# Filling the constant-one rows of the key stack by a DMA from a new DRAM input instead of a VectorE memset

A Trainium2 kernel in raw Bass, reviewed for correctness before it was run.

## The reference

~~~python
import numpy as np
import jax
import jax.numpy as jnp
def _softmax(x, axis=-1):
    return jax.nn.softmax(x, axis=axis)
def _gelu(x):
    return jax.nn.gelu(x, approximate=True)
def _silu(x):
    return jax.nn.silu(x)
def _sigmoid(x):
    return jax.nn.sigmoid(x)
def _layernorm(x, axis=-1, eps=1e-05):
    m = jnp.mean(x, axis=axis, keepdims=True)
    v = jnp.var(x, axis=axis, keepdims=True)
    return (x - m) / jnp.sqrt(v + eps)
def _scatter_add(tgt, idx, src, axis=0):
    return tgt.at[idx].add(src)
def _segment_sum(src, seg, n):
    return jax.ops.segment_sum(src, seg, n)
kernel_name = 'mk_sandwich_d1_jaxref_r8_cb19c7'
def setup_inputs(seed: int=0):
    np.random.seed(seed)
    _w = jnp.asarray
    def _L0_attn_setup():
        import jax, jax.numpy as jnp
        import numpy as np
        B, N, D_IN = (2, 256, 256)
        D_OUT, N_HEADS = (256, 16)
        D_HEAD = D_OUT // N_HEADS
        D_C_KV, D_C_Q = (64, 256)
        SCALE = D_HEAD ** 0.5
        key = jax.random.key(seed)
        ks = jax.random.split(key, 8)
        s = 0.02
        return {'x': jax.random.normal(ks[0], (B, N, D_IN), dtype=jnp.float32), 'W_DQ': jax.random.normal(ks[1], (D_C_Q, D_IN), dtype=jnp.float32) * s, 'W_UQ': jax.random.normal(ks[2], (D_OUT, D_C_Q), dtype=jnp.float32) * s, 'W_DKV': jax.random.normal(ks[3], (D_C_KV, D_IN), dtype=jnp.float32) * s, 'W_UK': jax.random.normal(ks[4], (D_OUT, D_C_KV), dtype=jnp.float32) * s, 'W_UV': jax.random.normal(ks[5], (D_OUT, D_C_KV), dtype=jnp.float32) * s, 'W_O': jax.random.normal(ks[6], (D_IN, D_OUT), dtype=jnp.float32) * s, 'b_O': jax.random.normal(ks[7], (D_IN,), dtype=jnp.float32) * s}
    _L0_attn_in = _L0_attn_setup()
    def _L0_ffn_setup():
        import jax, jax.numpy as jnp
        import numpy as np
        HIDDEN = 256
        INTER = 1024
        SCALE = 64.0
        def fwht(x):
            orig_shape = x.shape
            n = orig_shape[-1]
            x = x.reshape(-1, n)
            h = 1
            while h < n:
                x = x.reshape(-1, n // (2 * h), 2, h)
                a, b = (x[:, :, 0, :], x[:, :, 1, :])
                x = jnp.stack([a + b, a - b], axis=2).reshape(-1, n)
                h *= 2
            return (x / jnp.sqrt(jnp.asarray(n, x.dtype))).reshape(orig_shape)
        key = jax.random.key(seed)
        ks = jax.random.split(key, 8)
        inp = jax.random.normal(ks[0], (4, 256, HIDDEN), dtype=jnp.float32)
        SU_ug = jnp.where(jax.random.bernoulli(ks[1], 0.5, (HIDDEN,)), 1.0, -1.0).astype(jnp.float32)
        SU_dp = jnp.where(jax.random.bernoulli(ks[2], 0.5, (INTER,)), 1.0, -1.0).astype(jnp.float32)
        Wscale_ug = jax.random.uniform(ks[3], (2 * INTER,), jnp.float32, 0.5, 1.5)
        Wscale_dp = jax.random.uniform(ks[4], (HIDDEN,), jnp.float32, 0.5, 1.5)
        W_up = jax.random.normal(ks[5], (INTER, HIDDEN), dtype=jnp.float32) * 0.02
        W_gate = jax.random.normal(ks[6], (INTER, HIDDEN), dtype=jnp.float32) * 0.02
        W_down = jax.random.normal(ks[7], (HIDDEN, INTER), dtype=jnp.float32) * 0.02
        return {'input': inp, 'SU_ug': SU_ug, 'SU_dp': SU_dp, 'Wscale_ug': Wscale_ug, 'Wscale_dp': Wscale_dp, 'W_up': W_up, 'W_gate': W_gate, 'W_down': W_down}
    _L0_ffn_in = _L0_ffn_setup()
    _d = {'L0_attn_x': _L0_attn_in['x'], 'L0_attn_W_DQ': _L0_attn_in['W_DQ'], 'L0_attn_W_UQ': _L0_attn_in['W_UQ'], 'L0_attn_W_DKV': _L0_attn_in['W_DKV'], 'L0_attn_W_UK': _L0_attn_in['W_UK'], 'L0_attn_W_UV': _L0_attn_in['W_UV'], 'L0_attn_W_O': _L0_attn_in['W_O'], 'L0_attn_b_O': _L0_attn_in['b_O'], 'L0_ffn_SU_ug': _L0_ffn_in['SU_ug'], 'L0_ffn_SU_dp': _L0_ffn_in['SU_dp'], 'L0_ffn_Wscale_ug': _L0_ffn_in['Wscale_ug'], 'L0_ffn_Wscale_dp': _L0_ffn_in['Wscale_dp'], 'L0_ffn_W_up': _L0_ffn_in['W_up'], 'L0_ffn_W_gate': _L0_ffn_in['W_gate'], 'L0_ffn_W_down': _L0_ffn_in['W_down']}
    _x0 = _d['L0_attn_x']
    _d['L0_attn_x'] = jax.random.normal(jax.random.fold_in(jax.random.key(seed), 1), (4, 1024, 256), dtype=_x0.dtype)
    del _x0
    return _d
def reference(L0_attn_x, L0_attn_W_DQ, L0_attn_W_UQ, L0_attn_W_DKV, L0_attn_W_UK, L0_attn_W_UV, L0_attn_W_O, L0_attn_b_O, L0_ffn_SU_ug, L0_ffn_SU_dp, L0_ffn_Wscale_ug, L0_ffn_Wscale_dp, L0_ffn_W_up, L0_ffn_W_gate, L0_ffn_W_down):
    def _L0_attn_ref(x, W_DQ, W_UQ, W_DKV, W_UK, W_UV, W_O, b_O):
        import jax, jax.numpy as jnp
        import numpy as np
        B, N, D_IN = (2, 256, 256)
        D_OUT, N_HEADS = (256, 16)
        D_HEAD = D_OUT // N_HEADS
        D_C_KV, D_C_Q = (64, 256)
        SCALE = D_HEAD ** 0.5
        Bc, Nc, _ = x.shape
        c_q = jnp.einsum('bnc,qc->bnq', x, W_DQ)
        q = jnp.einsum('bnq,dq->bnd', c_q, W_UQ)
        c_kv = jnp.einsum('bnc,kc->bnk', x, W_DKV)
        k = jnp.einsum('bnk,dk->bnd', c_kv, W_UK)
        v = jnp.einsum('bnk,dk->bnd', c_kv, W_UV)
        q = q.reshape(Bc, Nc, N_HEADS, D_HEAD).transpose(0, 2, 1, 3)
        k = k.reshape(Bc, Nc, N_HEADS, D_HEAD).transpose(0, 2, 1, 3)
        v = v.reshape(Bc, Nc, N_HEADS, D_HEAD).transpose(0, 2, 1, 3)
        scores = jnp.einsum('bhqd,bhkd->bhqk', q, k) / SCALE
        causal = jnp.tril(jnp.ones((Nc, Nc), dtype=bool))
        scores = jnp.where(causal, scores, -jnp.inf)
        attn = jax.nn.softmax(scores, axis=-1)
        ctx = jnp.einsum('bhqk,bhkd->bhqd', attn, v)
        ctx = ctx.transpose(0, 2, 1, 3).reshape(Bc, Nc, D_OUT)
        return jnp.einsum('bnd,cd->bnc', ctx, W_O) + b_O
    def _L0_ffn_ref(input, SU_ug, SU_dp, Wscale_ug, Wscale_dp, W_up, W_gate, W_down):
        import jax, jax.numpy as jnp
        import numpy as np
        HIDDEN = 256
        INTER = 1024
        SCALE = 64.0
        def fwht(x):
            orig_shape = x.shape
            n = orig_shape[-1]
            x = x.reshape(-1, n)
            h = 1
            while h < n:
                x = x.reshape(-1, n // (2 * h), 2, h)
                a, b = (x[:, :, 0, :], x[:, :, 1, :])
                x = jnp.stack([a + b, a - b], axis=2).reshape(-1, n)
                h *= 2
            return (x / jnp.sqrt(jnp.asarray(n, x.dtype))).reshape(orig_shape)
        n = SU_ug.shape[0]
        x = input.reshape(-1, n)
        x = fwht(x * SU_ug) / SCALE
        x_up = x @ W_up.T * (Wscale_ug[:INTER] * SCALE)
        x_gate = x @ W_gate.T * (Wscale_ug[INTER:] * SCALE)
        x = jax.nn.silu(x_gate) * x_up
        x = fwht(x * SU_dp) / SCALE
        x = x @ W_down.T * (Wscale_dp * SCALE)
        return x.reshape(input.shape)
    x = L0_attn_x
    x = x + _layernorm(_L0_attn_ref(_layernorm(x, axis=-1), L0_attn_W_DQ, L0_attn_W_UQ, L0_attn_W_DKV, L0_attn_W_UK, L0_attn_W_UV, L0_attn_W_O, L0_attn_b_O), axis=-1)
    x = x + _layernorm(_L0_ffn_ref(_layernorm(x, axis=-1), L0_ffn_SU_ug, L0_ffn_SU_dp, L0_ffn_Wscale_ug, L0_ffn_Wscale_dp, L0_ffn_W_up, L0_ffn_W_gate, L0_ffn_W_down), axis=-1)
    return x
_drawn_inputs = setup_inputs
def setup_inputs(seed=0):
    import zlib
    import numpy as np
    out = dict(_drawn_inputs(seed))
    spreads = {}
    factors = {'L0_attn_W_DQ': 8.0, 'L0_attn_W_UQ': 8.0, 'L0_attn_W_UK': 8.0}
    for name, (base, spread) in spreads.items():
        noise = np.random.default_rng([zlib.crc32(name.encode()), seed]).standard_normal(out[name].shape)
        drawn = base * np.exp(spread * noise) if base else spread * noise
        out[name] = jnp.asarray(drawn.astype(out[name].dtype))
    for name, factor in factors.items():
        out[name] = (out[name] * factor).astype(out[name].dtype)
    return out
~~~

## The kernel before

This version passed the check below.

Parts that the change does not touch are left out, as marked.

~~~python
from contextlib import ExitStack
import concourse.bass as bass
from concourse import mybir
P = 128
B, N, D = 4, 1024, 256
H, DH = 16, 16
CKV = 64
J = 1024
TT = N // P
CH = 512
NCH = N // CH
TC = CH // P
DT = D // P
JT = J // P
QUAD = 4
QUADS = H // QUAD
VW = DH + 1
FOLDS = (DT * 2 * J // CH, JT // 2)
STRIPS = [(0, 0), (0, 1), (0, 2), (1, 0), (1, 1), (2, 0)]
KS = len(STRIPS) * DH
KM = KS + 3
SA_END, PROJECT_START = 0.70, 0.72
ROOT_STEPS = {"ln1": 2, "lna": 4, "lnx": 4, "lnf": 4}
AHEAD = 98
PARTS = 4
LAST_KEYS = (3, 4)
KEY_TILES = [0, 7, 1, 6, 2, 5, 3, 4]
EPS = 1e-5
MASKED = -3.0e38
F32 = mybir.dt.float32
BF16 = mybir.dt.bfloat16
ALU = mybir.AluOpType
ACT = mybir.ActivationFunctionType
AX_X = mybir.AxisListType.X
# ... lines 35 to 88 left out
LATENCY = 140
DMA_TIME = {"mt": 4000, "stack": 14000}
class Merge:
# ... lines 92 to 112 left out
    def emit(self, step):
        kind, now = step[0], self.starts(step)
        pe, others = work(step)
        if kind in RING:
            self.free["PE"] = now = now + pe
        for engine, time in others:
            self.free[engine] = now = max(self.free[engine], now + LATENCY) + time
# ... lines 120 to 155 left out
def weight(step):
    pe, others = work(step)
    return pe + sum(time for _, time in others)
def place_of(kt):
    return KEY_TILES.index(kt)
# ... lines 161 to 217 left out
RING = {"st": "S", "sa": "X", "mt": "X", "xt": "X", "q": "X", "ckv": "X", "v": "X", "k": "X",
# ... lines 219 to 229 left out
            for step in schedule(segment):
                if step[0] == "pv":
                    slot, step = f"V{step[3]}", ("pv", step[1], step[3])
                    if (segment, step) in self.place:
                        continue
                elif step[0] in ("gu", "dn") and step[3]:
                    continue
                elif step[0] in RING:
                    ring = RING[step[0]]
                    slot = f"{ring}{turn[ring] % 2}"
                    turn[ring] += 1
                else:
                    continue
                if step[0] in ("gu", "dn"):
                    step = step[:3]
                self.place[segment, step] = slot, count.get(slot, 0)
                count[slot] = count.get(slot, 0) + 1
            self.count[segment] = count
    def of(self, segment, b, *step):
        slot, before = self.place[segment, step]
        if segment != "first":
            before = self.count["first"].get(slot, 0) + before + b * self.count["body"].get(slot, 0)
        return slot, before
LINKS = {"ln1": 1, "mt": 2, "ct": 1, "wo": 1, "gu": 1, "dn": 1}
def links_of(step):
    return (0, 2, 0)[step[2]] if step[0] == "ln2" else LINKS.get(step[0], 0)
class Links:
    def __init__(self):
        self.total = {s: sum(links_of(step) for step in schedule(s) if ends(step))
                      for s in ("first", "body", "last")}
        self.now = 0
    def start(self, segment, b):
        assert segment == "first" or self.now == self.total[self.segment]
        self.segment, self.now = segment, 0
        self.base = 0 if segment == "first" else self.total["first"] + b * self.total["body"]
    def count(self):
        self.now += 1
        return self.base + self.now
def wait_past(engine, semaphore, count):
    if not (isinstance(count, int) and count == 0):
        engine.wait_ge(semaphore, count)
def layer(nc, x, w_dq, w_uq_t, w_dkv_t, w_uk_t, w_uv_t, w_o_t, b_o, su_ug, su_dp, wscale_ug,
          wscale_dp, w_up_t, w_gate_t, w_down_t, hadamard, identity, causal, out):
    turns = PsumTurns()
    links = Links()
    x_tiles = x.rearrange("b (t p) d -> b p t d", p=P)
    out_tiles = out.rearrange("b (t p) d -> b t p d", p=P)
    q_scratch = nc.dram_tensor("q_scratch", [3, H, DH, N], BF16, kind="Internal")
    k_scratch = nc.dram_tensor("k_scratch", [3, H, DH, N], BF16, kind="Internal")
    with ExitStack() as ctx:
        def sb(name, shape, dt=F32):
            return ctx.enter_context(nc.sbuf_tensor(name, shape, dt))
        def sem(name):
            return ctx.enter_context(nc.semaphore(name))
        psum = {}
        for ring, width in (("S", 2 * CH), ("V", CH), ("X", CH)):
            for i in range(2):
                psum[f"{ring}{i}"] = ctx.enter_context(nc.psum_tensor(f"psum_{ring}{i}", [P, width], F32))
        ident = sb("ident", [P, P])
        hada = sb("hada", [P, P])
        mask = sb("mask", [P, CH], BF16)
        wq = sb("wq", [P, DT, D])
        wdkv = sb("wdkv", [P, DT, P])
        wuk = sb("wuk", [P, D])
        wuv = sb("wuv", [P, D])
        wo = sb("wo", [P, DT, D])
        bo = sb("bo", [P, D])
        wug = sb("wug", [P, DT, 2 * J])
        wd = sb("wd", [P, JT, D])
        signs_ug = sb("signs_ug", [P, DT])
        signs_dp = sb("signs_dp", [P, JT])
        xa = sb("xa", [P, TT, D])
        xr = sb("xr", [P, TT, D])
        xT = sb("xT", [P, DT, N])
        ckvT = sb("ckvT", [P, N])
        parts = sb("parts", [P, 3, DT, N], BF16)
        rest = sb("rest", [P, 2, CH])
        q_stack = sb("q_stack", [P, H, N], BF16)
        k_stack = sb("k_stack", [P, H, N], BF16)
        v_ones = sb("v_ones", [P, TT, H * VW + 16])
        probs = sb("probs", [P, 2, QUAD, N])
        ctx_raw = sb("ctx_raw", [P, QUADS, N])
        ctx_n = sb("ctx_n", [P, 2, D])
        ctx_nT = sb("ctx_nT", [P, 2, D])
        row_max = sb("row_max", [P, QUAD, TT])
        row_max0 = sb("row_max0", [P, QUAD, TT - TC])
        max_rest = sb("max_rest", [QUAD * TT, P])
        max_parts = sb("max_parts", [QUAD * TT, 3, P], BF16)
        rden = sb("rden", [P, 2, H])
        norms = ("ln1", "lna", "lnx", "lnf")
        stats = {k: sb(f"stats_{k}", [P, TT, 6]) for k in norms}
        mv = {k: sb(f"mv_{k}", [P, TT, 2]) for k in norms}
        rstd = {k: sb(f"rstd_{k}", [P, TT]) for k in norms}
        var_eps = {k: sb(f"var_eps_{k}", [P, TT]) for k in norms}
        shift = {k: sb(f"shift_{k}", [P, TT]) for k in norms[1:]}
        scaled_mean = sb("scaled_mean", [P, TT])
        minus_half = sb("minus_half", [P, TT])
        zeros = sb("zeros", [P, TT])
        hT = [probs[:, i].rearrange("p h n -> p (h n)").rearrange("p (j n) -> p j n", j=JT) for i in range(2)]
        y = probs[:, 1, 0:2, :].rearrange("p a n -> p (a n)").rearrange("p (t d) -> p t d", d=D)
        spare = parts[:].rearrange("p s c n -> p (s c n)").bitcast(F32)
        tanh_g = spare[:, 0:2 * CH].rearrange("p (i n) -> p i n", i=2)
        gated = spare[:, 2 * CH:4 * CH].rearrange("p (i n) -> p i n", i=2)
        ffn_raw = spare[:, 4 * CH:5 * CH].rearrange("p (i n) -> p i n", i=2)
        ffn_n = spare[:, 5 * CH:6 * CH].rearrange("p (i n) -> p i n", i=2)
        w_raw = probs[:, 0].rearrange("p h n -> p (h n)").rearrange("p (c j) -> p c j", c=DT)
        w_mix = probs[:, 1].rearrange("p h n -> p (h n)").rearrange("p (c j) -> p c j", c=DT)
        d_mix = [ctx_raw[:, 2 * i:2 * i + 2, :].rearrange("p a n -> p (a n)") for i in range(2)]
        scale_ug = xr[:].rearrange("p t d -> p (t d)")
        scale_dp = ctx_nT[:, 0]
        w_dq_sb = q_stack[:, 0, :].bitcast(F32).rearrange("p (t c) -> p t c", t=DT)
        w_uq_sb = q_stack[:, 1, :].bitcast(F32).rearrange("p (t c) -> p t c", t=DT)
        psum_filled = {s: sem(f"psum_filled_{s}") for s in psum}
        psum_taken = {s: sem(f"psum_taken_{s}") for s in psum}
        proj_loaded = sem("proj_loaded")
        ffn_loaded = sem("ffn_loaded")
        xa_loaded = sem("xa_loaded")
        xr_loaded = sem("xr_loaded")
        out_stored = sem("out_stored")
        pads_ready = sem("pads_ready")
        ones_ready = sem("ones_ready")
        w_mixed = sem("w_mixed")
        folded = sem("folded")
        ln1_stats = sem("ln1_stats")
        root_steps = {k: sem(f"root_steps_{k}") for k in norms}
        xn_ready = sem("xn_ready")
        part0_ready = sem("part0_ready")
        part1_ready = sem("part1_ready")
        part2_ready = sem("part2_ready")
        parts_stored = sem("parts_stored")
        stacks_loaded = sem("stacks_loaded")
        row_max_ready = sem("row_max_ready")
        max_parts_ready = sem("max_parts_ready")
        max_loaded = sem("max_loaded")
        masked = sem("masked")
        ln2_stats = sem("ln2_stats")
        x2n_ready = sem("x2n_ready")
        tanh_ready = sem("tanh_ready")
        ln3_stats = sem("ln3_stats")
        ffn_ready = sem("ffn_ready")
        out_ready = sem("out_ready")
        dve_done = sem("dve_done")
        started = sem("started")
        block = ctx.enter_context(nc.Block())
        def segments(engine, emit):
            emit("first", -1)
            with engine.Fori(0, B - 1) as b:
                emit("body", b)
            emit("last", B - 1)
        def wait_apart(engine, semaphore, count):
            if not isinstance(count, int):
                engine.compute_val(count)
            engine.wait_ge(started, 1)
            engine.wait_ge(semaphore, count)
        def chunk(ch):
            return slice(CH * ch, CH * (ch + 1))
        @block.sync
        def _(sp):
            sp.dma_start(xa[:], x_tiles[0]).then_inc(xa_loaded, 16)
            sp.dma_start(w_dq_sb, w_dq.rearrange("(t p) c -> p t c", p=P)).then_inc(proj_loaded, 16)
            sp.dma_start(w_uq_sb, w_uq_t.rearrange("(t p) c -> p t c", p=P)).then_inc(proj_loaded, 16)
            sp.dma_start(ident[:], identity).then_inc(proj_loaded, 16)
            sp.wait_ge(pads_ready, 1)
            sp.dma_start(wdkv[:, :, 0:CKV], w_dkv_t.rearrange("(t p) c -> p t c", p=P)).then_inc(proj_loaded, 16)
            sp.dma_start(wuk[0:CKV, :], w_uk_t).then_inc(proj_loaded, 16)
            sp.dma_start(wuv[0:CKV, :], w_uv_t).then_inc(proj_loaded, 16)
            for dst, src in (
                (w_raw[:, :, 0:J], w_up_t.rearrange("(t p) j -> p t j", p=P)),
                (w_raw[:, :, J:2 * J], w_gate_t.rearrange("(t p) j -> p t j", p=P)),
                (d_mix[0].rearrange("p (t c) -> p t c", c=D), w_down_t.rearrange("(t p) c -> p t c", p=P)),
                (hada[:], hadamard), (mask[:], causal),
                (signs_ug[:], su_ug),
                (signs_dp[:], su_dp),
                (scale_ug, wscale_ug.partition_broadcast(P)), (scale_dp, wscale_dp.partition_broadcast(P)),
                (bo[:], b_o.partition_broadcast(P)), (wo[:], w_o_t.rearrange("(t p) c -> p t c", p=P)),
            ):
                sp.dma_start(dst, src).then_inc(ffn_loaded, 16)
            def store_parts(i, which):
                scratch = (q_scratch, k_scratch)[which]
                wait_apart(sp, part2_ready, 8 * i + 4 * which + 4)
                if not (isinstance(i, int) and i == 0):
                    wait_apart(sp, stacks_loaded, 16 * 12 * i)
                for s in range(3):
                    sp.dma_start(scratch[s].rearrange("(t h) p n -> (h p) t n", t=DT), parts[:, s])\
                      .then_inc(parts_stored, 16)
            def load_stacks(i):
                for which, stack, scratch in ((0, q_stack, q_scratch), (1, k_stack, k_scratch)):
                    sp.wait_ge(parts_stored, 48 * (2 * i + which + 1))
                    for s, pair in enumerate(STRIPS):
                        sp.dma_start(stack[DH * s:DH * (s + 1)], scratch[pair[which]].rearrange("h p n -> p h n"))\
                          .then_inc(stacks_loaded, 16)
            def emit(segment, b):
                for step in results(segment):
                    kind = step[0]
                    if kind in ("q", "k") and step[1:] == (DT - 1, NCH - 1):
                        store_parts(b + 1, 0 if kind == "q" else 1)
                    if kind == "stack":
                        if segment == "body":
                            slot, before = turns.of(segment, b, "st", QUADS - 1, KEY_TILES[-1], QUAD - 1)
                            wait_apart(sp, psum_filled[slot], before + 1)
                        load_stacks(b + 1)
                    if kind == "mt":
                        _, ahead, quad = step
                        sp.wait_ge(max_parts_ready, QUADS * (b + ahead) + quad + 1)
                        for j in range(3):
                            row = q_stack[KS + j:KS + j + 1, QUAD * quad:QUAD * (quad + 1), :]
                            sp.dma_start(row.rearrange("o h (t n) -> o (h t) n", n=P), max_parts[:, j, :])\
                              .then_inc(max_loaded, 16)
                    if step == ("st", 0, 0, 0) and segment == "body":
                        slot, before = turns.of(segment, b, *step)
                        wait_apart(sp, psum_filled[slot], before + 1)
                        sp.dma_start(xa[:], x_tiles[b + 1]).then_inc(xa_loaded, 16)
                    if kind == "fin":
                        t = TC * step[1] + step[2]
                        wait_apart(sp, out_ready, b * TT + t + 1)
                        sp.dma_start(out_tiles[b, t], xr[:, t, :]).then_inc(out_stored, 16)
                if segment == "first":
                    sp.wait_ge(folded, FOLDS[0])
                    sp.dma_start(xr[:], x_tiles[0]).then_inc(xr_loaded, 16)
                if segment == "body":
                    wait_apart(sp, out_stored, 16 * TT * (b + 1))
                    sp.dma_start(xr[:], x_tiles[b + 1]).then_inc(xr_loaded, 16)
            segments(sp, emit)
            sp.wait_ge(out_stored, 16 * TT * B)
        @block.gpsimd
        def _(pool):
# ... lines 456 to 528 left out
        def _(act):
# ... lines 530 to 608 left out
            segments(act, emit)
        @block.vector
        def _(dve):
            def moments(key, tile, source):
                return nc.vector.bn_stats(stats[key][:, tile, :], source)
            def aggregate(key, tile):
                return nc.vector.bn_aggr(mv[key][:, tile, :], stats[key][:, tile, :])
            def normalise(dst, source, key, t):
                return nc.vector.tensor_scalar(dst, source, mv[key][:, t, 0:1], rstd[key][:, t:t + 1],
                                               ALU.subtract, ALU.mult)
            def emit(segment, b):
                links.start(segment, b)
                splits = 0
                for step in results(segment):
# ... lines 623 to 630 left out
                    if kind == "sa":
                        _, _, quad, h, qt, k0, keys = step
                        if k0 + keys < (qt + 1) * P:
                            nc.vector.tensor_reduce(row_max0[:, h, qt - TC:qt - TC + 1], src[:, 0:keys], AX_X, ALU.max)\
                              .then_inc(psum_taken[slot], 1)
                        else:
                            nc.vector.tensor_tensor_reduce(src[:, 0:keys], src[:, 0:keys], mask[:, CH - keys:CH],
                                                           1.0, MASKED, ALU.add, ALU.max,
                                                           row_max[:, h, qt:qt + 1]).then_inc(psum_taken[slot], 1)
                            last_piece = slot, before
                    if kind == "mt":
                        _, ahead, quad = step
                        dve.wait_ge(psum_taken[last_piece[0]], last_piece[1] + 1)
                        nc.vector.tensor_tensor(row_max[:, :, TC:TT], row_max[:, :, TC:TT], row_max0[:], ALU.max)\
                          .then_inc(row_max_ready, 1)
                        dve.wait_ge(psum_filled[slot], before + 1)
                        wait_past(dve, max_loaded, 48 * (QUADS * (b + ahead) + quad))
                        done = links.count()
                        nc.vector.tensor_scalar(max_parts[:, 0, :], src[0:QUAD * TT, 0:P], -1.0, None, ALU.mult)\
                          .then_inc(dve_done, 1)
                        dve.wait_ge(dve_done, done)
                        done = links.count()
                        nc.vector.scalar_tensor_tensor(out=max_rest[:], in0=src[0:QUAD * TT, 0:P], scalar=-1.0,
                                                       in1=max_parts[:, 0, :], op0=ALU.mult, op1=ALU.subtract)\
                          .then_inc(psum_taken[slot], 1)
                        dve.wait_ge(psum_taken[slot], before + 1)
                        nc.vector.tensor_copy(max_parts[:, 1, :], max_rest[:]).then_inc(dve_done, 1)
                        dve.wait_ge(dve_done, done)
                        nc.vector.tensor_tensor(max_parts[:, 2, :], max_rest[:], max_parts[:, 1, :], ALU.subtract)\
                          .then_inc(max_parts_ready, 1)
                    if kind == "ln1":
# ... lines 662 to 675 left out
                    if kind in ("q", "k"):
# ... lines 677 to 680 left out
                        dve.wait_ge(part0_ready, n + 1)
                        nc.vector.tensor_tensor(rest[:, splits % 2], src[:], parts[:, 0, dt, chunk(ch)], ALU.subtract)\
                          .then_inc(psum_taken[slot], 1)
                        dve.wait_ge(psum_taken[slot], before + 1)
                        nc.vector.tensor_copy(parts[:, 1, dt, chunk(ch)], rest[:, splits % 2])\
                          .then_inc(part1_ready, 1)
                        splits += 1
                    if kind == "ct":
                        t = step[1]
                        heads = src[:, 0:CH].rearrange("p (h w) -> p h w", h=H)
                        done = links.count()
                        nc.vector.reciprocal(rden[:, t % 2, :], heads[:, :, DH]).then_inc(dve_done, 1)
                        dve.wait_ge(dve_done, done)
                        if t > 1:
                            other, uses = turns.of(segment, b, "cn", t - 2)
                            dve.wait_ge(psum_filled[other], uses + 1)
                        nc.vector.tensor_tensor(ctx_n[:, t % 2].rearrange("p (h w) -> p h w", h=H), heads[:, :, 0:DH],
                                                rden[:, t % 2, :].unsqueeze(2).broadcast_to((P, H, DH)), ALU.mult)\
                          .then_inc(psum_taken[slot], 1)
                    if kind == "wo":
                        t = step[1]
                        nc.vector.tensor_tensor(y[:, t, :], src[:, 0:D], bo[:], ALU.add).then_inc(psum_taken[slot], 1)
                        dve.wait_ge(psum_taken[slot], before + 1)
                        done = links.count()
# ... lines 705 to 711 left out
                    if kind == "ln2" and step[2] == 1:
# ... lines 713 to 716 left out
                        for t in tiles:
                            last = nc.vector.scalar_tensor_tensor(out=xr[:, t, :], in0=y[:, t, :],
                                                                  scalar=rstd["lna"][:, t:t + 1], in1=xr[:, t, :],
                                                                  op0=ALU.mult, op1=ALU.add)
                        done = links.count()
                        last.then_inc(dve_done, 1)
                        dve.wait_ge(dve_done, done)
                        for t in tiles:
                            last = moments("lnx", t, xr[:, t, :])
                        done = links.count()
                        last.then_inc(dve_done, 1)
                        wait_apart(dve, dve_done, done)
                        for t in tiles:
                            last = aggregate("lnx", t)
                        last.then_inc(ln2_stats, 1)
                    if kind == "gu":
                        _, ch, jt = step
                        dve.wait_ge(tanh_ready, b * NCH * JT + JT * ch + jt + 1)
                        done = links.count()
                        nc.vector.scalar_tensor_tensor(out=gated[:, jt % 2], in0=tanh_g[:, jt % 2], scalar=1.0,
                                                       in1=src[:, 0:CH], op0=ALU.add, op1=ALU.mult)\
                          .then_inc(dve_done, 1)
                        dve.wait_ge(dve_done, done)
                        nc.vector.tensor_tensor(hT[ch][:, jt, :], gated[:, jt % 2], src[:, CH:2 * CH], ALU.mult)\
                          .then_inc(psum_taken[slot], 1)
                    if kind == "dn":
                        t = TC * step[1] + step[2]
                        wait_apart(dve, psum_taken[slot], before + 1)
                        done = links.count()
                        moments("lnf", t, ffn_raw[:, t % 2]).then_inc(dve_done, 1)
                        wait_apart(dve, dve_done, done)
                        aggregate("lnf", t).then_inc(ln3_stats, 1)
                    if step == ("mix", 0):
                        dve.wait_ge(ffn_loaded, 16 * 11)
                        nc.vector.tensor_tensor(w_mix[:, 0], w_raw[:, 0], w_raw[:, 1], ALU.add)
                        nc.vector.tensor_tensor(w_mix[:, 1], w_raw[:, 0], w_raw[:, 1], ALU.subtract)
                        nc.vector.tensor_scalar(signs_ug[:], signs_ug[:], D ** -0.5, None, ALU.mult)
                        nc.vector.tensor_scalar(signs_dp[:], signs_dp[:], 0.5 * J ** -0.5, None, ALU.mult)\
                          .then_inc(w_mixed, 1)
                    if step == ("mix", 1):
                        for stage in range(3):
                            a, z = (m.rearrange("p (o two s) -> p o two s", two=2, s=D << stage)
                                    for m in (d_mix[stage % 2], d_mix[1 - stage % 2]))
                            dve.wait_ge(w_mixed, 1 + stage)
                            nc.vector.tensor_tensor(z[:, :, 0], a[:, :, 0], a[:, :, 1], ALU.add)
                            nc.vector.tensor_tensor(z[:, :, 1], a[:, :, 0], a[:, :, 1], ALU.subtract)\
                              .then_inc(w_mixed, 1)
            nc.vector.memset(k_stack[KS:P], 1.0).then_inc(ones_ready, 1)
            segments(dve, emit)
        @block.tensor
        def _(pe):
            def emit(segment, b):
                for step in schedule(segment):
                    kind = step[0]
                    if kind in RING:
                        part = step[3] if kind in ("gu", "dn") else 0
                        step = step[:3] if kind in ("gu", "dn") else step
                        slot, before = turns.of(segment, b, *step)
                        dst = psum[slot]
                        if kind != "mt" and part == 0:
                            wait_past(pe, psum_taken[slot], before)
                    if kind == "wq":
                        pe.wait_ge(proj_loaded, 16 * 6)
                        for ct in range(DT):
                            for t in range(DT):
                                last = nc.tensor.matmul(dst[:, D * ct:D * (ct + 1)], w_dq_sb[:, t, P * ct:P * (ct + 1)],
                                                        w_uq_sb[:, t, :], start=(t == 0), stop=(t == DT - 1))
                        last.then_inc(psum_filled[slot], 1)
                    if kind == "xt":
                        _, ch, c = step
                        pe.wait_ge(xn_ready, b + 2)
                        for t in range(TC):
                            last = nc.tensor.transpose(dst[:, P * t:P * (t + 1)],
                                                       xa[:, TC * ch + t, P * c:P * (c + 1)], ident[:])
                        last.then_inc(psum_filled[slot], 1)
                    if kind in ("q", "ckv"):
                        dt, ch = (step[1], step[2]) if kind == "q" else (0, step[1])
                        wait_taken(segment, b, slot, *(("xt", ch, c) for c in range(DT)))
                        if (kind, dt, ch) == ("q", 0, 0) and segment == "first":
                            wait_taken(segment, b, slot, ("wq",))
                        for c in range(DT):
                            w = wq[:, c, P * dt:P * (dt + 1)] if kind == "q" else wdkv[:, c, :]
                            last = nc.tensor.matmul(dst[:], w, xT[:, c, chunk(ch)], start=(c == 0), stop=(c == DT - 1))
                        last.then_inc(psum_filled[slot], 1)
                    if kind == "v":
                        n = step[1]
                        wait_taken(segment, b, slot, ("ckv", 2 * n // TC))
                        for i in range(2):
                            t = 2 * n + i
                            last = nc.tensor.matmul(dst[:, D * i:D * (i + 1)], ckvT[:, P * t:P * (t + 1)], wuv[:],
# ... lines 807 to 813 left out
                    if kind == "sa":
                        _, ahead, quad, h, qt, k0, keys = step
                        head = QUAD * quad + h
                        if (quad, h, qt, k0) == (0, 0, 0, 0):
                            pe.wait_ge(stacks_loaded, 16 * 12 * (b + ahead + 1))
                        nc.tensor.matmul(dst[:, 0:keys], q_stack[0:KS, head, P * qt:P * (qt + 1)],
                                         k_stack[0:KS, head, k0:k0 + keys], start=True, stop=True)\
                          .then_inc(psum_filled[slot], 1)
                    if kind == "mt":
                        _, ahead, quad = step
                        pe.wait_ge(row_max_ready, QUADS * (b + ahead) + quad + 1)
                        wait_past(pe, psum_taken[slot], before)
                        nc.tensor.transpose(dst[0:QUAD * TT, 0:P], row_max[:].rearrange("p h t -> p (h t)"), ident[:])\
                          .then_inc(psum_filled[slot], 1)
                    if kind == "st":
                        _, quad, kt, h = step
                        head = QUAD * quad + h
                        if (kt, h) == (0, 0):
                            pe.wait_ge(max_loaded, 48 * (QUADS * b + quad + 1))
                        for q0 in range(kt * P // CH * CH, N, CH):
                            cols = slice(max(q0, kt * P), q0 + CH)
                            last = nc.tensor.matmul(dst[:, cols], k_stack[0:KM, head, P * kt:P * (kt + 1)],
                                                    q_stack[0:KM, head, cols], start=True, stop=True)
                        last.then_inc(psum_filled[slot], 1)
                    if kind == "pv":
                        _, quad, kt, half = step
                        slot, before = turns.of(segment, b, "pv", quad, half)
                        if kt == 0:
                            wait_past(pe, psum_taken[slot], before)
                        pe.wait_ge(masked, (b * QUADS + quad) * TT + place_of(kt) + 1)
                        q0 = max(CH * half, kt * P)
                        last_keys = kt == LAST_KEYS[half]
# ... lines 846 to 867 left out
                    if kind == "wo":
                        t = step[1]
                        wait_taken(segment, b, slot, ("cn", t))
                        for c in range(DT):
                            last = nc.tensor.matmul(dst[:, 0:D], ctx_nT[:, t % 2, P * c:P * (c + 1)], wo[:, c, :],
                                                    start=(c == 0), stop=(c == DT - 1))
                        last.then_inc(psum_filled[slot], 1)
                    if kind == "x2t":
                        _, ch, c = step
                        pe.wait_ge(x2n_ready, b * NCH + ch + 1)
                        for t in range(TC):
                            last = nc.tensor.transpose(dst[:, P * t:P * (t + 1)], y[:, TC * ch + t, P * c:P * (c + 1)],
                                                       ident[:])
                        last.then_inc(psum_filled[slot], 1)
                    if kind == "gu":
                        _, ch, jt = step
                        if (ch, jt, part) == (0, 0, 0):
                            pe.wait_ge(folded, sum(FOLDS))
                        if part == 0:
                            wait_taken(segment, b, slot, *(("x2t", ch, c) for c in range(DT)))
                        i, c = divmod(part, DT)
                        j0 = (J, 0)[i] + P * jt
                        last = nc.tensor.matmul(dst[:, CH * i:CH * (i + 1)], wug[:, c, j0:j0 + P], xT[:, c, chunk(ch)],
                                                start=(c == 0), stop=(c == DT - 1))
                        if part == PARTS - 1:
                            last.then_inc(psum_filled[slot], 1)
                    if kind == "dn":
                        _, ch, t = step
                        if part == 0:
                            wait_taken(segment, b, slot, ("gu", ch, JT - 1))
                        for jt in range(JT // PARTS * part, JT // PARTS * (part + 1)):
                            last = nc.tensor.matmul(dst[:, 0:D], hT[ch][:, jt, P * t:P * (t + 1)], wd[:, jt, :],
                                                    start=(jt == 0), stop=(jt == JT - 1))
                        if part == PARTS - 1:
                            last.then_inc(psum_filled[slot], 1)
                    if kind in ("wug", "wd"):
                        if step == ("wug", 0, 0):
                            pe.wait_ge(ffn_loaded, 16 * 11)
                        pe.wait_ge(w_mixed, 1 if kind == "wug" else 4)
                        rhs = w_mix[:, step[1], chunk(step[2])] if kind == "wug" else d_mix[1][:, chunk(step[1])]
                        nc.tensor.matmul(dst[:, 0:CH], hada[:], rhs, start=True, stop=True).then_inc(psum_filled[slot], 1)
                if segment == "first":
                    pe.wait_ge(ones_ready, 1)
                    pe.wait_ge(pads_ready, 2)
            def wait_taken(segment, b, own, *steps):
                places = dict(turns.of(segment, b, *step) for step in steps)
                for slot, before in places.items():
                    if slot != own:
                        pe.wait_ge(psum_taken[slot], before + 1)
            segments(pe, emit)
def kernel(**inputs):
    import numpy as np
    import concourse.bacc as bacc
    from concourse.bass_utils import run_bass_kernel_spmd
    a = {k[3:]: np.asarray(v) for k, v in inputs.items()}
    sylvester = np.ones((1, 1), np.float32)
    while len(sylvester) < P:
        sylvester = np.block([[sylvester, sylvester], [sylvester, -sylvester]])
    bf16 = mybir.dt.np(BF16)
    causal = np.zeros((P, CH), np.float32)
    causal[:, CH - P:] = np.where(np.arange(P)[None, :] > np.arange(P)[:, None], MASKED, 0.0)
    arrays = {
        "x": a["attn_x"], "w_dq": a["attn_W_DQ"], "w_uq_t": a["attn_W_UQ"].T, "w_dkv_t": a["attn_W_DKV"].T,
        "w_uk_t": a["attn_W_UK"].T, "w_uv_t": a["attn_W_UV"].T, "w_o_t": a["attn_W_O"].T, "b_o": a["attn_b_O"],
        "su_ug": a["ffn_SU_ug"].reshape(DT, P).T, "su_dp": a["ffn_SU_dp"].reshape(JT, P).T, "wscale_ug": a["ffn_Wscale_ug"],
        "wscale_dp": a["ffn_Wscale_dp"], "w_up_t": a["ffn_W_up"].T, "w_gate_t": a["ffn_W_gate"].T,
        "w_down_t": a["ffn_W_down"].T, "hadamard": sylvester, "identity": np.eye(P, dtype=np.float32),
        "causal": causal.astype(bf16),
    }
    arrays = {k: np.ascontiguousarray(v) for k, v in arrays.items()}
    nc = bacc.Bacc("TRN2", target_bir_lowering=False, num_devices=1)
    args = [nc.dram_tensor(k, v.shape, mybir.dt.from_np(v.dtype), kind="ExternalInput").ap()
            for k, v in arrays.items()]
    args.append(nc.dram_tensor("out", (B, N, D), F32, kind="ExternalOutput").ap())
    layer(nc, *args)
    result = run_bass_kernel_spmd(nc, [arrays], core_ids=[0])
    return result.results[0]["out"]
~~~

## The change

The score matmul carries the negated row maximum through three extra contraction rows, so rows `KS:KM` of `k_stack` must hold 1.0. The change takes the start-up memset of `k_stack[KS:P]` off VectorE. It loads just the three rows that are used from a small bf16 DRAM tensor `ones`, on the SP queue behind the weight loads. TensorE waits for that DMA's own semaphore at the end of the first segment, where it used to wait for the memset.

~~~diff
--- before.py
+++ after.py
@@ -268,9 +268,9 @@
 def wait_past(engine, semaphore, count):
     if not (isinstance(count, int) and count == 0):
         engine.wait_ge(semaphore, count)
 def layer(nc, x, w_dq, w_uq_t, w_dkv_t, w_uk_t, w_uv_t, w_o_t, b_o, su_ug, su_dp, wscale_ug,
-          wscale_dp, w_up_t, w_gate_t, w_down_t, hadamard, identity, causal, out):
+          wscale_dp, w_up_t, w_gate_t, w_down_t, hadamard, identity, causal, ones, out):
     turns = PsumTurns()
     links = Links()
     x_tiles = x.rearrange("b (t p) d -> b p t d", p=P)
     out_tiles = out.rearrange("b (t p) d -> b t p d", p=P)
@@ -346,9 +346,9 @@
         xa_loaded = sem("xa_loaded")
         xr_loaded = sem("xr_loaded")
         out_stored = sem("out_stored")
         pads_ready = sem("pads_ready")
-        ones_ready = sem("ones_ready")
+        ones_loaded = sem("ones_loaded")
         w_mixed = sem("w_mixed")
         folded = sem("folded")
         ln1_stats = sem("ln1_stats")
         root_steps = {k: sem(f"root_steps_{k}") for k in norms}
@@ -403,8 +403,9 @@
                 (scale_ug, wscale_ug.partition_broadcast(P)), (scale_dp, wscale_dp.partition_broadcast(P)),
                 (bo[:], b_o.partition_broadcast(P)), (wo[:], w_o_t.rearrange("(t p) c -> p t c", p=P)),
             ):
                 sp.dma_start(dst, src).then_inc(ffn_loaded, 16)
+            sp.dma_start(k_stack[KS:KM], ones).then_inc(ones_loaded, 16)
             def store_parts(i, which):
                 scratch = (q_scratch, k_scratch)[which]
                 wait_apart(sp, part2_ready, 8 * i + 4 * which + 4)
                 if not (isinstance(i, int) and i == 0):
@@ -760,9 +761,8 @@
                             dve.wait_ge(w_mixed, 1 + stage)
                             nc.vector.tensor_tensor(z[:, :, 0], a[:, :, 0], a[:, :, 1], ALU.add)
                             nc.vector.tensor_tensor(z[:, :, 1], a[:, :, 0], a[:, :, 1], ALU.subtract)\
                               .then_inc(w_mixed, 1)
-            nc.vector.memset(k_stack[KS:P], 1.0).then_inc(ones_ready, 1)
             segments(dve, emit)
         @block.tensor
         def _(pe):
             def emit(segment, b):
@@ -906,9 +906,9 @@
                         pe.wait_ge(w_mixed, 1 if kind == "wug" else 4)
                         rhs = w_mix[:, step[1], chunk(step[2])] if kind == "wug" else d_mix[1][:, chunk(step[1])]
                         nc.tensor.matmul(dst[:, 0:CH], hada[:], rhs, start=True, stop=True).then_inc(psum_filled[slot], 1)
                 if segment == "first":
-                    pe.wait_ge(ones_ready, 1)
+                    pe.wait_ge(ones_loaded, 16)
                     pe.wait_ge(pads_ready, 2)
             def wait_taken(segment, b, own, *steps):
                 places = dict(turns.of(segment, b, *step) for step in steps)
                 for slot, before in places.items():
@@ -931,9 +931,9 @@
         "w_uk_t": a["attn_W_UK"].T, "w_uv_t": a["attn_W_UV"].T, "w_o_t": a["attn_W_O"].T, "b_o": a["attn_b_O"],
         "su_ug": a["ffn_SU_ug"].reshape(DT, P).T, "su_dp": a["ffn_SU_dp"].reshape(JT, P).T, "wscale_ug": a["ffn_Wscale_ug"],
         "wscale_dp": a["ffn_Wscale_dp"], "w_up_t": a["ffn_W_up"].T, "w_gate_t": a["ffn_W_gate"].T,
         "w_down_t": a["ffn_W_down"].T, "hadamard": sylvester, "identity": np.eye(P, dtype=np.float32),
-        "causal": causal.astype(bf16),
+        "causal": causal.astype(bf16), "ones": np.ones((KM - KS, H, N), bf16),
     }
     arrays = {k: np.ascontiguousarray(v) for k, v in arrays.items()}
     nc = bacc.Bacc("TRN2", target_bir_lowering=False, num_devices=1)
     args = [nc.dram_tensor(k, v.shape, mybir.dt.from_np(v.dtype), kind="ExternalInput").ap()
~~~

## The check

The check is the build for the chip, then a run in the instruction-level simulator with its race detector on. The run must end, and the outputs must be finite and agree with the reference within bounds. The ways it can end:

A. it passes
B. a data race: two accesses to the same memory (SBUF, PSUM or DRAM) that nothing orders, a PSUM bank conflict among them
C. a semaphore race: a wait that different increments can meet, or an increment or clear that is not ordered with a wait and can change what the wait sees
D. deadlock or hang: instructions wait on each other for ever, whether the build finds the cycle, the simulator stops, or the run times out
E. NaN or inf turns up in an output or on the way
F. wrong values: finite, but they differ from the reference by more than the check allows
G. a read of memory that was never written or still holds another tile's data, or an access out of bounds
H. the build refuses the kernel: no space, an operand or instruction that the hardware rules do not allow, or a check of the builder such as low-precision accumulation
I. the chip stops the program with an error

## The review, before the run

**Coverage of the constant rows (most doubtful place).** The memset wrote partitions 96 to 127 of `k_stack`; the DMA writes fewer. `STRIPS` has six entries and `DH` is 16, so `KS` = 96 and `KM` = 99. The DMA fills partitions 96, 97 and 98.

The shown readers of `k_stack` are two matmuls. `sa` reads `k_stack[0:KS, ...]`. `st` reads `k_stack[0:KM, head, ...]`, which ends at partition 98. `load_stacks` writes `DH * s` to `DH * (s + 1)` for s = 0..5, which is partitions 0 to 95. The two sources together cover exactly 0 to 98, for every head and column.

Partitions 99 to 127 are now unwritten, and nothing shown reads them. The same matmul already stops at `KM` on `q_stack`, whose rows past 98 no shown code fills, apart from the weights parked in heads 0 and 1.

**Order of the write and its reads.** The only reader of rows 96 to 98 is `st`. Its wait `48 * (QUADS * b + quad + 1)` and its use of `b` without `ahead` place it in the body and last segments only, since with b = -1 the count would be zero or negative. TensorE executes `pe.wait_ge(ones_loaded, 16)` at the end of "first", before the loop. That orders every later `st`, on all trips.

**Other accesses to the same bytes.** `load_stacks` rewrites partitions 0 to 95 of `k_stack` on each trip and never touches 96 and above. The `mt` row DMAs go to `q_stack`, a different tensor. The startup weights `w_dq_sb` and `w_uq_sb` alias `q_stack`, not `k_stack`. So the rows are written once and never again, and there is no WAR or WAW pair.

**Semaphore counts.** `ones_loaded` is incremented by one DMA, by 16, and waited for once at 16. No other DMA shares it, so no mixture of partial completions can meet the wait. By the Trainium skill's DMA page, a three-row HWDGE transfer may run on few engines, with the issuer posting the remainder at once. Only the full 16 means landed, and 16 is what is waited for.

`ffn_loaded` keeps its 11 DMAs against `16 * 11`, because the new DMA is outside that loop. `proj_loaded` keeps six.

**Deadlock.** The new DMA waits for nothing. SP reaches it after `sp.wait_ge(pads_ready, 1)`, a wait that already preceded other weight loads, and before any wait in `emit`. TensorE's wait therefore adds no cycle. On VectorE only a leading instruction goes away. The shown waits on `dve_done` go through `links.count()`, and the memset was not counted there.

**Shapes and dtypes.**
- `np.ones((KM - KS, H, N), bf16)` is [3, 16, 1024], equal to `k_stack[KS:KM]`.
- Both sides are bf16, so the HWDGE copy does not cast.
- Each partition receives a contiguous 32 KiB row, which gives few descriptors.
- The partition is dim 0 of the SBUF pattern.

**Argument order.** `"ones"` is inserted last in `arrays`, after `"causal"`. `layer` takes `causal, ones, out`. The `out` argument is appended after the dictionary, so positions match. `bf16` is defined above its use.

**Resources.** One semaphore replaces another and no SBUF is added. The extra 96 KiB DRAM input is small.

**Numerics.** 1.0 is exact in bf16, so the matmul operands are the same as before.

**Residual risk.** The Pool and Act bodies are partly elided. A leftover `ones_ready` there would be a Python error, and a reader of rows past 98 would see unwritten memory. Both would have to be in code the change leaves alone; the three shown uses of `ones_ready` are all replaced. The coverage question deserves the least trust, and the slice `0:KM` closes it in the code shown.

Chances: A 93%, B 2%, C 1%, D 1%, E 0.5%, F 0.5%, G 1%, H 1%, I 0%.

Forecast: A

## The result

The version passed the check.

## Which parts matter

Each of these was run through the same check:

- the change without its part at lines 407 to 407 (from `def store_parts(i, which):`) of the kernel before: deadlocked ("DeadlockException: Deadlock detected! / simulate(): machine quiescent with 9 timeline(s) still parked — deadlock: /   core 0 I-1253: parked on SemWait { wait: SyncWait { sync_type: semaphore, id: 100, ant_name: Some("psum_filled_S0"), wait_mode: sem_ge_reg, wait_value: None, wait_reg: Some("Activation_tmp_1250") }, receive_overhead_ns: 8 }")

## Why

The change moves the writer of the constant rows from VectorE to a DMA on the SP queue. Three things must hold: the rows read are all written, the write lands before the first read, and the new semaphore is met.

**Coverage.** `KS = len(STRIPS) * DH` is 6 × 16 = 96, and `KM = KS + 3` is 99. The new line `sp.dma_start(k_stack[KS:KM], ones).then_inc(ones_loaded, 16)` writes partitions 96 to 98. `load_stacks` writes `stack[DH * s:DH * (s + 1)]` for s from 0 to 5, which is partitions 0 to 95.

The `st` matmul reads `k_stack[0:KM, head, ...]`, and `sa` reads `k_stack[0:KS, ...]`. Partitions 99 to 127 lose their writer, but no reader printed above reaches them. A DMA one row short on both sides, or an `st` whose two operands both read up to `P`, would mean a read of bytes never written. Neither slip was run.

**Order of write and read.** TensorE executes `pe.wait_ge(ones_loaded, 16)` at the end of the first segment, in program order before `with engine.Fori(0, B - 1) as b:`. In the first segment b is -1, so the `st` wait `48 * (QUADS * b + quad + 1)` would be 48 × (-4 + quad + 1), which is never positive. The counts therefore place `st` in the later segments, behind the wait. The printed `k_stack` matmul that takes `ahead`, and so can run in the first segment, is `sa`, which does not touch the new rows. Nothing printed writes rows 96 to 98 of `k_stack` a second time, so one wait is enough for all trips.

**The count.** One DMA adds 16 to `ones_loaded`, and one wait asks for 16. The Trainium skill's page "DMA: Bandwidth & Descriptors" says that on the hardware path the issuer posts the increments of unused engines at once. If both access patterns keep three as their slowest dimension, three engines run and 13 is posted immediately. A wait for 13 or less could then pass before the data lands. That slip was not run.

**Who depends on the increment.** In code order, SP issues the new DMA after the weight loads and before `segments(sp, emit)`. The only wait ahead of it in that stretch is `sp.wait_ge(pads_ready, 1)`, which was there before. TensorE's wait comes later, after its whole first segment. So TensorE waits for SP, and that part of SP does not wait for TensorE.

The run with the DMA left out shows that this increment is necessary. `ones_loaded` then has no other source, and TensorE can never pass its wait. The timeline printed from that run is parked on `psum_filled_S0` with a register count, with the wait register named `Activation_tmp_1250`. That fits ScalarE waiting, in a loop, for a PSUM fill that the stopped TensorE never makes.

**Values and arguments.** The array is `np.ones((KM - KS, H, N), bf16)`, with the same shape and dtype as the destination. It comes last in `arrays`, just before `out` is appended, and `layer` takes `causal, ones, out`.

**Not settled.** The deadlocked run lists nine parked timelines and prints one, so TensorE's own wait is inferred from the code. The other parts of the change were not left out singly. No timing was shown, so any gain is not run.

## On a chip

The simulator pass does not settle how the 16 increments of this three-row DMA arrive on hardware, where the DMA page says an intermediate value does not tell which bytes have landed. The code waits for the full 16, so by that page the data is there. Nothing shown measures a chip run.

## The review in hindsight

The forecast was right. Two steps decided it. The first was the row arithmetic: `load_stacks` covers partitions 0 to 95, the DMA covers 96 to 98, and `st` stops at `KM`. That disposed of the 29 partitions that lost their writer. The second was working the `st` wait count at b = -1, which indicates that no `st` sits in the first segment ahead of `pe.wait_ge(ones_loaded, 16)`.

The deadlock paragraph is borne out by the pass. Under semaphore counts the review named one DMA as the increment of `ones_loaded`, and in the other run removing it stopped the kernel. It did not spell out that consequence, but nothing in its reasoning went wrong. Its remaining doubt, a leftover `ones_ready` or another reader of the high rows, was stated as a risk with a small chance, and the pass removed it for the code as run.

## What to carry to other kernels

When a fill moves from a compute engine to a DMA and also shrinks, list every reader's partition range against the union of the remaining writers. Give the DMA its own semaphore and wait for the full 16 ahead of the first reader, because the DMA page says lower values do not mean the data has landed. Check that the issuing queue reaches the DMA without waiting for anything that the engine does only after its own wait for that DMA. Check also that the increment is there: with the sole increment missing, the simulator here reported a deadlock, and the timeline it printed was parked on a PSUM semaphore rather than on the new one.
